# A change to a kernel

A Trainium2 kernel in raw Bass. Each change is traced through the code before it is run; then its result is given, and at the end why.

## The inputs

From the reference program:

~~~python
kernel_name = 'mk_cond_seq_d1_seqx_r2_a1fec1'
~~~

The reference program's inputs, by name, type and shape:

~~~text
x: float32 [32, 128, 512]
cond_1024: float32 [32, 512]
mask_BxSxSx11_ik0: int32 [32, 128, 128, 11]
L0_cond_W_self: float32 [512, 1024]
L0_cond_b_self: float32 [512]
L0_cond_w_bias: float32 [11]
L0_cond_b_bias: float32 []
L0_cond_Wq: float32 [2, 512, 512]
L0_cond_bq: float32 [2, 512]
L0_cond_Wk: float32 [2, 512, 512]
L0_cond_bk: float32 [2, 512]
L0_cond_Wout: float32 [2, 16, 32, 512]
L0_cond_bout: float32 [2, 512]
~~~

## The kernel

This version passes the check below. Parts that the changes do not touch are left out, as marked.

~~~python
from contextlib import ExitStack
import numpy as np
import concourse.bass as bass
from concourse import mybir
F32 = mybir.dt.float32
F32R = mybir.dt.float32r
I32 = mybir.dt.int32
ALU = mybir.AluOpType
ACT = mybir.ActivationFunctionType
AX_X = mybir.AxisListType.X
P = 128
NEG = -9000000000000000.0
def cond_gat_kernel(nc, xkT, xrT, xT, condT, member, adj, WvT, WqqT, b_self, w_bias, b_bias, WqT, bq, WkT, bk,
                    WoT, bout, v_dram, out):
    B, _, FC, N = xT.shape
    F = FC * P
    G, _, _, GB, R = xrT.shape
    L = w_bias.shape[1]
    M = N - R
    MP, DH, D = 32, 32, 2
    HP = F // (2 * DH)
    NB = N // 32
    TOK, REST, KT = GB * N, GB * R, B * M
    KH = KT // 2
    BH = B // 2
    KB = KT // P
    SCALE = float(1.0 / np.sqrt(DH))
    assert HP == 2 * FC and KT % P == 0 and 4 * MP == P and KH <= 512
    with ExitStack() as ctx:
        def sb(name, shape, dt=F32, where=ctx):
            return where.enter_context(nc.sbuf_tensor(name, shape, dt))
        def sem(name):
            return ctx.enter_context(nc.semaphore(name))
        wv_hi, wv_lo = sb("wv_hi", [P, FC, F], F32R), sb("wv_lo", [P, FC, F], F32R)
        kT = sb("kT", [P, HP, KT])
        sf_kv = sb("sf_kv", [P, FC, KT])
        cvec = sb("cvec", [P, F], F32R)
        onehot = sb("onehot", [P, KT], F32R)
        ones = sb("ones", [P, P])
        ind = sb("ind", [P, B])
        cond_sb = sb("cond_sb", [P, FC, P])
        bself_c, bq_c, bk_c = sb("bself_c", [P, FC]), sb("bq_c", [P, HP]), sb("bk_c", [P, HP])
# ... lines 43 to 49 left out
        comb_c = [sb(f"comb_c{k}", [P, NB * M]) for k in range(2)]
        comb = [sb(f"comb{k}", [P, GB, NB * M]) for k in range(2)]
# ... lines 52 to 61 left out
        with ExitStack() as first:
            kv_hi, kv_lo = sb("kv_hi", [P, FC, KT], F32R, first), sb("kv_lo", [P, FC, KT], F32R, first)
        qT = sb("qT", [P, HP, TOK])
        x_res = sb("x_res", [P, 2, FC, N])
        with ExitStack() as first:
            wk_hi, wk_lo = sb("wk_hi", [P, FC, 2 * F], F32R, first), sb("wk_lo", [P, FC, 2 * F], F32R, first)
        k_bd = sb("k_bd", [P, HP, GB, P])
        v_bd = sb("v_bd", [P, GB, HP, 2 * DH])
        with ExitStack() as first:
            v_out = [sb(f"v_out{k}", [P, 2 * F], F32, first)[:, 0:F] for k in range(2)]
        wT = [sb(f"wT{k}", [P, HP, N]) for k in range(2)]
        SLOTS = 10
        with ExitStack() as first:
            stage = [sb(f"stage{k}", [P, F], F32, first) for k in range(SLOTS)]
        s = [sb(f"s{k}", [P, HP * NB, 32]) for k in range(3)]
        w = [sb(f"w{k}", [P, HP * NB, 32]) for k in range(2)]
        psum = ctx.enter_context(nc.psum_tensor("psum", [P, 8, 512], F32))
        bank = [psum[:, k, :] for k in range(8)]
        aff = [psum[:, 3:5, :], psum[:, 5:7, :]]
        out_ps = bank[7]
        stage_full = [sem(f"stage_full{k}") for k in range(SLOTS)]
        xk_full = [sem(f"xk_full{c}") for c in range(FC + 1)]
        cond_full, small_full, bout_full = sem("cond_full"), sem("small_full"), sem("bout_full")
        raw_full = [sem(f"raw_full{k}") for k in range(2)]
        adj_full, comb_full = sem("adj_full"), [sem(f"comb_full{k}") for k in range(2)]
        v_out_free = [sem(f"v_out_free{k}") for k in range(2)]
        v_full = sem("v_full")
        xres_full = [sem(f"xres_full{k}") for k in range(2)]
        stored = [sem(f"stored{k}") for k in range(2)]
        ones_ready, onehot_zeroed = sem("ones_ready"), sem("onehot_zeroed")
        k_zeroed, v_zeroed, w_zeroed, w_preset = sem("k_zeroed"), sem("v_zeroed"), sem("w_zeroed"), sem("w_preset")
        w_rounded, w_split = sem("w_rounded"), sem("w_split")
        xk_rounded, xk_split = sem("xk_rounded"), sem("xk_split")
        xk_paired, xk_summed, kv_sums_done, kv_onehot = sem("xk_paired"), sem("xk_summed"), sem("kv_sums_done"), sem("kv_onehot")
        cond_done, cond_rounded, cond_split = sem("cond_done"), sem("cond_rounded"), sem("cond_split")
        bk_scaled = sem("bk_scaled")
        kv_mm, kv_kept, kv_rounded, kv_split = sem("kv_mm"), sem("kv_kept"), sem("kv_rounded"), sem("kv_split")
        key_mm, key_kept = sem("key_mm"), sem("key_kept")
        val_mm, val_kept = sem("val_mm"), sem("val_kept")
        x_rounded, x_split, x_paired, x_summed = sem("x_rounded"), sem("x_split"), sem("x_paired"), sem("x_summed")
        sums_done, onehot_done = sem("sums_done"), sem("onehot_done")
        sf_mm, sf_kept, sf_rounded, sf_split, kv_filled = sem("sf_mm"), sem("sf_kept"), sem("sf_rounded"), sem("sf_split"), sem("kv_filled")
        q_mm, q_kept = sem("q_mm"), sem("q_kept")
        kbd_done = sem("kbd_done")
        adj_step, comb_done = sem("adj_step"), sem("comb_done")
        aff_done, s_done, s_added, s_maxed, s_shifted, s_exped = (sem("aff_done"), sem("s_done"), sem("s_added"),
                                                                  sem("s_maxed"), sem("s_shifted"), sem("s_exped"))
        s_summed, s_inverted, w_done, wt_done = sem("s_summed"), sem("s_inverted"), sem("w_done"), sem("wt_done")
        pv_done, sf_added, result_done = sem("pv_done"), sem("sf_added"), sem("result_done")
        SMALLS = 6
        NKV, NKEY, NVAL = 2 * FC, 2 * HP, D * KB
        WV, WQQ, WK, WO, WQ = 0, 4, 8, 16, 24
        LOADS = 32
        def split_index(load):
            return load if load < WQQ else load - FC
        def key_unit(i):
            pair, k = divmod(i, 4)
            return 2 * pair + k % 2, k // 2
        def early_bank(u):
            return u % 6
        def early_freed(u):
            if u < NKV:
                return kv_rounded, u + 1
            if u < NKV + NKEY:
                return key_kept, u - NKV + 1
            return val_kept, u - NKV - NKEY + 1
        MAIN = [("sum", 0, 0)]
# ... lines 129 to 131 left out
        def main_bank(u):
            return bank[MAIN.index(u) % 3]
        def main_freed(u):
            kind, g, o = u
            if kind == "sum":
                return onehot_done, g + 1
            if kind == "self":
                return sf_rounded, g * FC + o + 1
            return q_kept, g * HP + o + 1
        block = ctx.enter_context(nc.Block())
        @block.sync
        def _(sp):
            def load_weight(i):
# ... lines 145 to 161 left out
                else:
                    half, c = divmod(i - WQ, FC)
                    src = WqT[c * P:(c + 1) * P, half * F:(half + 1) * F]
                sp.dma_start(stage[slot][:], src).then_inc(stage_full[slot], 16)
            def load_raw(g, h):
                if g > 0:
                    sp.wait_ge(x_split, (g - 1) * 2 + h + 1)
                    sp.wait_ge(x_paired, (g - 1) * 2 + h + 1)
                sp.dma_start(x_raw[:, h].rearrange("p c (b r) -> p c b r", b=2),
                             xrT[g, :, :, 2 * h:2 * h + 2, :]).then_inc(raw_full[h], 16)
            def load_adj(g, k):
                if g * 2 + k > 0:
                    sp.wait_ge(adj_step, (g * 2 + k - 1) * 5 + 3)
                sp.dma_start(adj_sb[:].rearrange("p a l -> p (a l)"), adj[g, k]).then_inc(adj_full, 16)
            def spread_comb(g, k):
                sp.wait_ge(comb_done, g * 2 + k + 1)
                if g > 1:
                    sp.wait_ge(s_added, (g - 1) * GB)
                for d in range(D):
                    for b2 in range(2):
                        for e in range(2):
                            dst, src = (2 * d + e) * MP, (2 * d + b2) * MP
                            sp.dma_start(comb[g % 2][dst:dst + MP, 2 * k + b2, :], comb_c[k][src:src + MP, :]
                                         ).then_inc(comb_full[g % 2], 16)
            def load_values(g):
                if g > 0:
                    sp.wait_ge(pv_done, g * GB)
                for d in range(D):
                    for e in range(2):
                        row = (2 * d + e) * MP
                        for b in range(GB):
                            at = (g * GB + b) * M
                            sp.dma_start(v_bd[row:row + M, b, :, e * DH:(e + 1) * DH],
                                         v_dram[at:at + M, d, :].rearrange("m (h f) -> m h f", h=HP)
                                         [:, :, e * DH:(e + 1) * DH]).then_inc(v_full, 16)
            def load_res(g, b):
                i = g * GB + b
                if i >= 2:
                    sp.wait_ge(stored[b % 2], i // 2 * 16)
                sp.dma_start(x_res[:, b % 2], xT[i]).then_inc(xres_full[b % 2], 16)
            def store(g, b):
                i = g * GB + b
                sp.wait_ge(result_done, i + 1)
                sp.dma_start(out[i], x_res[:, b % 2]).then_inc(stored[b % 2], 16)
            for c in range(FC):
                sp.dma_start(xk_raw[:, c, 0:KH], xkT[0, :, c, :]).then_inc(xk_full[c], 16)
                load_weight(WV + c)
            sp.dma_start(cond_sb[:], condT.rearrange("(c p) b -> p c b", p=P)).then_inc(cond_full, 16)
            for c in range(FC):
                load_weight(WQQ + c)
            sp.dma_start(xk_raw[:, :, KH:KT], xkT[1]).then_inc(xk_full[FC], 16)
            sp.dma_start(ind[:], member).then_inc(small_full, 16)
            sp.dma_start(bself_c[:], b_self).then_inc(small_full, 16)
# ... lines 215 to 229 left out
            spread_comb(0, 1)
            load_raw(1, 0)
            load_raw(1, 1)
            for i in range(NVAL):
                d, r = divmod(i, KB)
                sp.wait_ge(val_kept, i + 1)
                sp.dma_start(v_dram[r * P:(r + 1) * P, d, :], v_out[i % 2]).then_inc(v_out_free[i % 2], 16)
            load_res(0, 0)
            load_res(0, 1)
            sp.wait_ge(v_zeroed, 1)
            for d in range(D):
                for e in range(2):
                    row = (2 * d + e) * MP + M
                    sp.dma_start(v_bd[row:row + 1, :, :, e * DH:(e + 1) * DH].rearrange("o b h g -> o (b h) g"),
                                 bout[d, e:e + 1]).then_inc(bout_full, 16)
            for k in range(2):
                sp.wait_ge(v_out_free[k], 16 * (NVAL // 2))
            load_values(0)
            for g in range(G):
                if g > 0:
                    load_res(g, 0)
# ... lines 251 to 271 left out
        def _(pe):
            def three_pass(ps, a_hi, a_lo, b_hi, b_lo, ready=None, close=True):
                for c in range(FC):
                    if ready is not None:
                        ready(c)
                    nc.tensor.matmul(ps, a_hi(c), b_hi(c), start=(c == 0), stop=False)
                    nc.tensor.matmul(ps, a_hi(c), b_lo(c), start=False, stop=False)
                    mm = nc.tensor.matmul(ps, a_lo(c), b_hi(c), start=False, stop=(close and c == FC - 1))
                return mm
            def early(u):
                if u >= 6:
                    pe.wait_ge(*early_freed(u - 6))
                return bank[early_bank(u)]
            def kv_main(h, o, ready=None):
                cols, toks = slice(o * P, (o + 1) * P), slice(h * KH, (h + 1) * KH)
                three_pass(early(h * FC + o)[:, 0:KH], lambda c: wv_hi[:, c, cols], lambda c: wv_lo[:, c, cols],
                           lambda c: xk_hi[:, c, toks], lambda c: xk_lo[:, c, toks], ready, close=False)
            def kv_cond(h, o):
                if o == 0:
                    pe.wait_ge(cond_split, 1)
                    pe.wait_ge(kv_onehot, h + 1)
                nc.tensor.matmul(bank[early_bank(h * FC + o)][:, 0:KH], cvec[:, o * P:(o + 1) * P],
                                 onehot[:, h * KH:(h + 1) * KH], start=False, stop=True).then_inc(kv_mm, 1)
            def kv_sums(h):
                pe.wait_ge(xk_summed, h + 1)
                if h == 0:
                    pe.wait_ge(ones_ready, 1)
                else:
                    pe.wait_ge(kv_onehot, 1)
                nc.tensor.matmul(bank[6][:, 0:KH], ones[:], x_pair[:, 0:KH], start=True, stop=True
                                 ).then_inc(kv_sums_done, 1)
            def split_of(load):
                return lambda c: pe.wait_ge(w_split, split_index(load) + c + 1)
            def first_ready(c):
                pe.wait_ge(xk_split, c + 1)
                pe.wait_ge(w_split, split_index(WV) + c + 1)
            kv_main(0, 0, first_ready)
            kv_main(0, 1)
            kv_main(0, 2)
            kv_sums(0)
            pe.wait_ge(cond_full, 16)
            for c in range(FC):
                pe.wait_ge(stage_full[WQQ + c], 16)
                mm = nc.tensor.matmul(bank[7], cond_sb[:, c, :], stage[WQQ + c][:], start=(c == 0), stop=(c == FC - 1))
            mm.then_inc(cond_done, 1)
# ... lines 317 to 343 left out
            def fresh(u):
                i = MAIN.index(u)
                if i >= 3:
                    pe.wait_ge(*main_freed(MAIN[i - 3]))
                else:
                    last = max(v for v in range(NKV + NKEY + NVAL) if early_bank(v) == i)
                    pe.wait_ge(*early_freed(last))
                return main_bank(u)
            def sums(g):
                ps = fresh(("sum", g, 0))
                pe.wait_ge(x_summed, (g + 1) * 2)
                nc.tensor.matmul(ps[:, 0:REST], ones[:], x_sum[:], start=True, stop=True).then_inc(sums_done, 1)
            def self_features(g, o):
                ps = fresh(("self", g, o))[:, 0:REST]
                cols = slice(o * P, (o + 1) * P)
                if o == 0:
                    pe.wait_ge(x_split, (g + 1) * 2)
                three_pass(ps, lambda c: wv_hi[:, c, cols], lambda c: wv_lo[:, c, cols],
                           lambda c: x_hi[:, c, :], lambda c: x_lo[:, c, :], close=False)
                if o == 0:
                    pe.wait_ge(onehot_done, g + 1)
                nc.tensor.matmul(ps, cvec[:, cols], onehot[:, 0:REST], start=False, stop=True).then_inc(sf_mm, 1)
            def queries(g, o):
                ps = fresh(("query", g, o))
                cols = slice(o * P, (o + 1) * P)
                if o == 0:
                    pe.wait_ge(sf_split, (g + 1) * FC)
                three_pass(ps, lambda c: wq_hi[:, c, cols], lambda c: wq_lo[:, c, cols],
                           lambda c: sf_hi[:, c].rearrange("p b n -> p (b n)"),
                           lambda c: sf_lo[:, c].rearrange("p b n -> p (b n)"),
                           split_of(WQ + o // FC * FC) if g == 0 and o % FC == 0 else None).then_inc(q_mm, 1)
            def scores(g, b):
                i = g * GB + b
                if b == 0:
                    pe.wait_ge(kbd_done, (g + 1) * 4)
                    pe.wait_ge(q_kept, (g + 1) * HP)
                if i >= 2:
                    pe.wait_ge(s_done, i - 1)
                else:
                    pe.wait_ge(val_kept, NVAL)
                for hp in range(HP):
                    mm = nc.tensor.matmul(aff[b % 2][:, hp // 4, hp % 4 * N:(hp % 4 + 1) * N], k_bd[:, hp, b, :],
                                          qT[:, hp, b * N:(b + 1) * N], start=True, stop=True)
                mm.then_inc(aff_done, 1)
            def attend(g, b):
                i = g * GB + b
                pe.wait_ge(wt_done, i + 1)
                if b == 0:
                    pe.wait_ge(v_full, (g + 1) * 16 * 4 * GB)
                    if g == 0:
                        pe.wait_ge(bout_full, 64)
                if i > 0:
                    pe.wait_ge(sf_added, i)
                for hp in range(HP):
                    rows = slice(hp % 2 * 2 * DH, (hp % 2 + 1) * 2 * DH)
                    mm = nc.tensor.matmul(out_ps[rows, hp // 2 * N:(hp // 2 + 1) * N], v_bd[:, b, hp, :],
                                          wT[i % 2][:, hp, :], start=True, stop=True)
                mm.then_inc(pv_done, 1)
            sums(0)
            for o in range(FC):
                self_features(0, o)
            for o in range(HP - 1):
                queries(0, o)
# ... lines 407 to 434 left out
        def _(act):
            def round_weight(i):
                act.wait_ge(stage_full[i % SLOTS], (i // SLOTS + 1) * 16)
                nc.scalar.activation(weight_hi(i), stage[i % SLOTS][:], ACT.Copy).then_inc(w_rounded, 1)
            def weight_hi(i):
                if i < WQQ:
                    return wv_hi[:, i, :]
                if i < WO:
                    half, c = divmod(i - WK, FC)
                    return wk_hi[:, c, half * F:(half + 1) * F]
                if i < WQ:
                    return wo_hi[(i - WO) // FC][:, (i - WO) % FC, :]
                half, c = divmod(i - WQ, FC)
                return wq_hi[:, c, half * F:(half + 1) * F]
            def kv_out(u):
                h, o = divmod(u, FC)
                toks = slice(h * KH, (h + 1) * KH)
                act.wait_ge(kv_mm, u + 1)
                ps = bank[early_bank(u)][:, 0:KH]
                nc.scalar.activation(sf_kv[:, o, toks], ps, ACT.Identity, bias=bself_c[:, o:o + 1]).then_inc(kv_kept, 1)
                nc.scalar.activation(kv_hi[:, o, toks], ps, ACT.Identity, bias=bself_c[:, o:o + 1]).then_inc(kv_rounded, 1)
            def key_out(i):
                hp, h = key_unit(i)
                act.wait_ge(key_mm, i + 1)
                nc.scalar.activation(kT[:, hp, h * KH:(h + 1) * KH], bank[early_bank(NKV + i)][:, 0:KH], ACT.Identity,
                                     bias=bk_c[:, hp:hp + 1], scale=SCALE).then_inc(key_kept, 1)
            def value_out(i):
                act.wait_ge(val_mm, i + 1)
                if i >= 2:
                    act.wait_ge(v_out_free[i % 2], i // 2 * 16)
                nc.scalar.activation(v_out[i % 2], bank[early_bank(NKV + NKEY + i)], ACT.Copy).then_inc(val_kept, 1)
            def round_x(g, h):
                act.wait_ge(raw_full[h], (g + 1) * 16)
                if g > 0:
                    act.wait_ge(sf_mm, g * FC)
                nc.scalar.activation(x_hi[:, :, h * 2 * R:(h + 1) * 2 * R], x_raw[:, h], ACT.Copy).then_inc(x_rounded, 1)
            def fill_kv(g):
                src = sf_kv[:, :, g * GB * M:(g + 1) * GB * M].rearrange("p c (b m) -> p c b m", b=GB)
                if g == 0:
                    act.wait_ge(val_mm, NVAL)
                else:
                    act.wait_ge(q_mm, g * HP)
                if g > 1:
                    act.wait_ge(result_done, (g - 1) * GB)
                nc.scalar.activation(sf[g % 2][:, :, :, 0:M], src, ACT.Copy).then_inc(kv_filled, 1)
                nc.scalar.activation(sf_hi[:, :, :, 0:M], src, ACT.Copy).then_inc(kv_filled, 1)
            def self_out(g, o):
                act.wait_ge(sf_mm, g * FC + o + 1)
                ps = main_bank(("self", g, o))[:, 0:REST].rearrange("p (b r) -> p b r", b=GB)
                nc.scalar.activation(sf[g % 2][:, o, :, M:N], ps, ACT.Identity, bias=bself_c[:, o:o + 1]).then_inc(sf_kept, 1)
                nc.scalar.activation(sf_hi[:, o, :, M:N], ps, ACT.Identity, bias=bself_c[:, o:o + 1]).then_inc(sf_rounded, 1)
            def query_out(g, o):
                act.wait_ge(q_mm, g * HP + o + 1)
                if o == 0 and g > 0:
                    act.wait_ge(aff_done, g * GB)
                nc.scalar.activation(qT[:, o, :], main_bank(("query", g, o)), ACT.Identity, bias=bq_c[:, o:o + 1]
                                     ).then_inc(q_kept, 1)
            def place_keys(g):
                if g == 0:
                    act.wait_ge(k_zeroed, 1)
                else:
                    act.wait_ge(aff_done, g * GB)
                for j in range(4):
                    rows = slice(j * MP, (j + 1) * MP)
                    nc.scalar.activation(k_bd[rows, :, :, j * MP:j * MP + M],
                                         kT[rows, :, g * GB * M:(g + 1) * GB * M].rearrange("p h (b m) -> p h b m", b=GB),
                                         ACT.Copy).then_inc(kbd_done, 1)
            def exponent(g, b):
                i = g * GB + b
                act.wait_ge(s_shifted, i + 1)
                nc.scalar.activation(s[i % 3][:, :, 0:M], s[i % 3][:, :, 0:M], ACT.Exp).then_inc(s_exped, 1)
            for c in range(FC):
                act.wait_ge(xk_full[c], 16)
                nc.scalar.activation(xk_hi[:, c, 0:KH], xk_raw[:, c, 0:KH], ACT.Copy).then_inc(xk_rounded, 1)
                round_weight(WV + c)
            act.wait_ge(xk_full[FC], 16)
            nc.scalar.activation(xk_hi[:, :, KH:KT], xk_raw[:, :, KH:KT], ACT.Copy).then_inc(xk_rounded, 1)
            round_weight(WK)
            round_weight(WK + 1)
            act.wait_ge(cond_done, 1)
            nc.scalar.activation(cvec[:], bank[7], ACT.Copy).then_inc(cond_rounded, 1)
            round_weight(WK + 2)
            round_weight(WK + 3)
# ... lines 518 to 521 left out
            for u in range(FC, NKV):
                kv_out(u)
                if u < NKV - 1:
                    round_weight(WK + 5 + u - FC)
            act.wait_ge(bk_scaled, 1)
            for i in range(NKEY):
                key_out(i)
                if i % 2 == 0:
                    round_weight(WO + i // 2)
            round_x(0, 0)
            round_x(0, 1)
            for i in range(NVAL):
                value_out(i)
                if i < 8:
                    round_weight(WQ + i)
            place_keys(0)
            fill_kv(0)
            for o in range(FC):
                self_out(0, o)
            query_out(0, 0)
            query_out(0, 1)
            round_x(1, 0)
# ... lines 544 to 548 left out
            for g in range(G):
# ... lines 550 to 556 left out
                self_out(n, 1)
                exponent(g, 0)
                self_out(n, 2)
                exponent(g, 1)
                self_out(n, 3)
                exponent(g, 2)
                place_keys(n)
                query_out(n, 0)
                query_out(n, 1)
                exponent(g, 3)
                query_out(n, 2)
                query_out(n, 3)
                if n + 1 < G:
# ... lines 570 to 577 left out
        def _(dve):
            def split_weight(i):
                j = split_index(i)
                dve.wait_ge(w_rounded, j + 1)
                if i < WQQ:
                    lo, hi = wv_lo[:, i, :], wv_hi[:, i, :]
                elif i < WO:
                    half, c = divmod(i - WK, FC)
                    lo, hi = wk_lo[:, c, half * F:(half + 1) * F], wk_hi[:, c, half * F:(half + 1) * F]
                elif i < WQ:
                    lo, hi = wo_lo[(i - WO) // FC][:, (i - WO) % FC, :], wo_hi[(i - WO) // FC][:, (i - WO) % FC, :]
                else:
                    half, c = divmod(i - WQ, FC)
                    lo, hi = wq_lo[:, c, half * F:(half + 1) * F], wq_hi[:, c, half * F:(half + 1) * F]
                nc.vector.tensor_tensor(lo, stage[i % SLOTS][:], hi.bitcast(F32), ALU.subtract).then_inc(w_split, 1)
            def kv_mark(h):
                dve.wait_ge(kv_sums_done, h + 1)
                if h == 0:
                    dve.wait_ge(small_full, 16 * SMALLS)
                nc.vector.scalar_tensor_tensor(
                    out=onehot[:, h * KH:(h + 1) * KH].rearrange("p (b m) -> p b m", m=M),
                    in0=bank[6][:, 0:KH].rearrange("p (b m) -> p b m", m=M), scalar=0.0,
                    in1=ind[:, h * BH:(h + 1) * BH].unsqueeze(2).broadcast_to([P, BH, M]),
                    op0=ALU.not_equal, op1=ALU.mult).then_inc(kv_onehot, 1)
            def kv_low(u):
                h, o = divmod(u, FC)
                toks = slice(h * KH, (h + 1) * KH)
                dve.wait_ge(kv_rounded, u + 1)
                dve.wait_ge(kv_kept, u + 1)
                nc.vector.tensor_tensor(kv_lo[:, o, toks], sf_kv[:, o, toks], kv_hi[:, o, toks].bitcast(F32),
                                        ALU.subtract).then_inc(kv_split, 1)
            def combine(g, k):
                i = g * 2 + k
                if i >= 2:
                    dve.wait_ge(comb_full[(g - 1) % 2], ((g - 1) // 2 * 16 + (k + 1) * 8) * 16)
                dve.wait_ge(adj_full, (i + 1) * 16)
                nc.vector.tensor_reduce(count[:], adj_sb[:], AX_X, ALU.add).then_inc(adj_step, 1)
                dve.wait_ge(adj_step, i * 5 + 1)
                nc.vector.tensor_tensor(adj_sb[:].bitcast(F32), adj_sb[:],
                                        wb_r[:].unsqueeze(1).broadcast_to([P, NB * M, L]), ALU.mult).then_inc(adj_step, 1)
                dve.wait_ge(adj_step, i * 5 + 2)
                nc.vector.tensor_reduce(comb_c[k][:], adj_sb[:].bitcast(F32), AX_X, ALU.add).then_inc(adj_step, 1)
                nc.vector.tensor_scalar(count[:], count[:], 0.0, NEG, ALU.is_le, ALU.mult).then_inc(adj_step, 1)
                dve.wait_ge(adj_step, i * 5 + 4)
                nc.vector.scalar_tensor_tensor(out=comb_c[k][:], in0=comb_c[k][:], scalar=bb_r[:, 0:1], in1=count[:],
                                               op0=ALU.add, op1=ALU.add).then_inc(comb_done, 1)
                dve.wait_ge(comb_done, i + 1)
                dve.nop().then_inc(adj_step, 1)
            def mark(g):
                dve.wait_ge(sums_done, g + 1)
                if g > 0:
                    dve.wait_ge(sf_mm, g * FC)
                else:
                    dve.wait_ge(kv_mm, NKV)
                nc.vector.scalar_tensor_tensor(
                    out=onehot[:, 0:REST].rearrange("p (b r) -> p b r", b=GB),
                    in0=main_bank(("sum", g, 0))[:, 0:REST].rearrange("p (b r) -> p b r", b=GB), scalar=0.0,
                    in1=ind[:, g * GB:(g + 1) * GB].unsqueeze(2).broadcast_to([P, GB, R]),
                    op0=ALU.not_equal, op1=ALU.mult).then_inc(onehot_done, 1)
            def self_low(g, o):
                dve.wait_ge(sf_rounded, g * FC + o + 1)
                dve.wait_ge(kv_filled, (g + 1) * 2)
                nc.vector.tensor_tensor(sf_lo[:, o], sf[g % 2][:, o], sf_hi[:, o].bitcast(F32), ALU.subtract
                                        ).then_inc(sf_split, 1)
            def turn_scores(g, b):
                i = g * GB + b
                dve.wait_ge(aff_done, i + 1)
                if i >= 3:
                    dve.wait_ge(w_done, i - 2)
                else:
                    dve.wait_ge(w_split, LOADS - FC)
                nc.vector.transpose(s[i % 3][:].rearrange("p a m -> p (a m)"), aff[b % 2].rearrange("p a n -> p (a n)")
                                    ).then_inc(s_done, 1)
            def top(g, b):
                i = g * GB + b
                dve.wait_ge(s_added, i + 1)
                nc.vector.tensor_reduce(t_red[i % 3][:], s[i % 3][:, :, 0:M], AX_X, ALU.max).then_inc(s_maxed, 1)
            def total(g, b):
                i = g * GB + b
                dve.wait_ge(s_exped, i + 1)
                nc.vector.tensor_reduce(t_red[i % 3][:], s[i % 3][:, :, 0:M], AX_X, ALU.add).then_inc(s_summed, 1)
                dve.wait_ge(s_summed, i + 1)
                nc.vector.reciprocal(t_red[i % 3][:], t_red[i % 3][:]).then_inc(s_inverted, 1)
            def turn_weights(g, b):
                i = g * GB + b
                dve.wait_ge(w_done, i + 1)
                if i >= 2:
                    dve.wait_ge(pv_done, i - 1)
                else:
                    dve.wait_ge(v_out_free[i], 16 * (NVAL // 2))
                nc.vector.transpose(wT[i % 2][:].rearrange("p h n -> p (h n)"), w[i % 2][:].rearrange("p a m -> p (a m)")
                                    ).then_inc(wt_done, 1)
            def result(g, b):
                i = g * GB + b
                dve.wait_ge(pv_done, i + 1)
                own = sf[g % 2][:, :, b, :]
                nc.vector.tensor_tensor(own, out_ps.rearrange("p (c n) -> p c n", c=FC), own, ALU.add).then_inc(sf_added, 1)
                dve.wait_ge(sf_added, i + 1)
                dve.wait_ge(xres_full[b % 2], (i // 2 + 1) * 16)
                slot = x_res[:, b % 2]
                nc.vector.scalar_tensor_tensor(out=slot, in0=own, scalar=0.0, in1=slot, op0=ALU.max, op1=ALU.add
                                               ).then_inc(result_done, 1)
            for c in range(FC):
                split_weight(WV + c)
            dve.wait_ge(small_full, 16 * SMALLS)
            nc.vector.tensor_scalar(bk_c[:], bk_c[:], SCALE, None, ALU.mult).then_inc(bk_scaled, 1)
            kv_mark(0)
            dve.wait_ge(cond_rounded, 1)
            nc.vector.tensor_tensor(cvec[B:2 * B, :], bank[7][B:2 * B, :], cvec[B:2 * B, :].bitcast(F32), ALU.subtract
# ... lines 687 to 762 left out
        def _(pool):
            def x_low(g, h):
                cols = slice(h * 2 * R, (h + 1) * 2 * R)
                pool.wait_ge(x_rounded, g * 2 + h + 1)
                nc.gpsimd.tensor_tensor(x_lo[:, :, cols], x_raw[:, h], x_hi[:, :, cols].bitcast(F32), ALU.subtract
                                        ).then_inc(x_split, 1)
                pair = x_pair[:, 0:4 * R].rearrange("p (c t) -> p c t", c=2)
                i = g * 2 + h
                if i > 0:
                    pool.wait_ge(x_summed, i)
                else:
                    pool.wait_ge(kv_sums_done, 2)
                nc.gpsimd.tensor_tensor(pair, x_raw[:, h, 0:2], x_raw[:, h, 2:4], ALU.add).then_inc(x_paired, 1)
                pool.wait_ge(x_paired, i + 1)
                if g > 0:
                    pool.wait_ge(sums_done, g)
                nc.gpsimd.tensor_tensor(x_sum[:, cols], pair[:, 0], pair[:, 1], ALU.add).then_inc(x_summed, 1)
            def add_comb(g, b):
                i = g * GB + b
                pool.wait_ge(s_done, i + 1)
                if b == 0:
                    pool.wait_ge(comb_full[g % 2], (g // 2 + 1) * 16 * 16)
                view = s[i % 3][:, :, 0:M].rearrange("p (h q) m -> p h q m", h=HP)
                nc.gpsimd.tensor_tensor(
                    view, view,
                    comb[g % 2][:, b, :].rearrange("p (q m) -> p q m", q=NB).unsqueeze(1).broadcast_to([P, HP, NB, M]),
                    ALU.add).then_inc(s_added, 1)
            def shift(g, b):
                i = g * GB + b
                pool.wait_ge(s_maxed, i + 1)
                nc.gpsimd.tensor_tensor(s[i % 3][:, :, 0:M], s[i % 3][:, :, 0:M],
                                        t_red[i % 3][:].unsqueeze(2).broadcast_to([P, HP * NB, M]),
                                        ALU.subtract).then_inc(s_shifted, 1)
            def normalise(g, b):
                i = g * GB + b
                pool.wait_ge(s_inverted, i + 1)
                if i >= 2:
                    pool.wait_ge(wt_done, i - 1)
                nc.gpsimd.tensor_tensor(w[i % 2][:, :, 0:M], s[i % 3][:, :, 0:M],
                                        t_red[i % 3][:].unsqueeze(2).broadcast_to([P, HP * NB, M]),
                                        ALU.mult).then_inc(w_done, 1)
# ... lines 804 to 809 left out
            for h in range(2):
                cols = slice(h * KH, (h + 1) * KH)
                if h == 1:
                    pool.wait_ge(xk_rounded, FC + 1)
                    nc.gpsimd.tensor_tensor(xk_lo[:, :, cols], xk_raw[:, :, cols], xk_hi[:, :, cols].bitcast(F32),
                                            ALU.subtract).then_inc(xk_split, 1)
                    pool.wait_ge(kv_sums_done, 1)
                nc.gpsimd.tensor_tensor(pair, xk_raw[:, 0:2, cols], xk_raw[:, 2:4, cols], ALU.add).then_inc(xk_paired, 1)
                pool.wait_ge(xk_paired, h + 1)
                nc.gpsimd.tensor_tensor(pair[:, 0], pair[:, 0], pair[:, 1], ALU.add).then_inc(xk_summed, 1)
            x_low(0, 0)
            x_low(0, 1)
            pool.wait_ge(key_mm, NKEY)
            nc.gpsimd.memset(k_bd[:], 0.0).then_inc(k_zeroed, 1)
            nc.gpsimd.memset(v_bd[:], 0.0).then_inc(v_zeroed, 1)
            pool.wait_ge(w_split, LOADS - FC)
            for k in range(2):
                nc.gpsimd.memset(w[k][:], 0.0).then_inc(w_zeroed, 1)
            pool.wait_ge(w_zeroed, 2)
            for k in range(2):
                nc.gpsimd.memset(w[k][:, :, M:M + 1], 1.0).then_inc(w_preset, 1)
            pool.wait_ge(w_preset, 2)
            x_low(1, 0)
            x_low(1, 1)
# ... lines 834 to 850 left out
_GROUPS = 8
def kernel(**inputs):
# ... lines 853 to 865 left out
    Wout, bout = _np.asarray(inputs["L0_cond_Wout"]), _np.asarray(inputs["L0_cond_bout"])
    B, N, F = x.shape
    G, GB, M = _GROUPS, B // _GROUPS, 20
    D, L = Wq.shape[0], adj.shape[-1]
    FC, HP = F // 128, F // 64
    xT = x.reshape(B, N, FC, 128).transpose(0, 3, 2, 1)
    xk = x[:, :M].reshape(2, B // 2 * M, FC, 128).transpose(0, 3, 2, 1)
    xr = x[:, M:].reshape(G, GB, N - M, FC, 128).transpose(0, 4, 3, 1, 2)
    both = _np.stack([adj[:, :, :M, :], adj[:, :M, :, :].transpose(0, 2, 1, 3)], axis=1)
    both = both.reshape(G, 2, 2, D, N // 32, 32, M, L).transpose(0, 1, 3, 2, 5, 4, 6, 7)
    both = both.reshape(G, 2, 128, N // 32 * M * L)
    def by_pair(a):
        return a.reshape(D, HP, 2, 32).transpose(0, 2, 3, 1).reshape(128, HP)
    def pair_columns(a):
        return a.reshape(D, HP, 2, 32, F).transpose(4, 1, 0, 2, 3).reshape(F, D * F)
    member = _np.zeros((128, B), _np.float32)
    for _i in range(B):
        member[_i, _i] = member[B + _i, _i] = 1.0
    cond4 = _np.zeros((F, 128), _np.float32)
    cond4[:, :B] = cond.T
    cond4[:, B:2 * B] = cond.T
    bout2 = bout.reshape(D, 1, HP, 2, 32).transpose(0, 3, 1, 2, 4)
    bout2 = _np.broadcast_to(bout2, (D, 2, GB, HP, 32)).reshape(D, 2, GB * HP, 32)
    named = {
        "xkT": xk, "xrT": xr, "xT": xT, "condT": cond4, "member": member, "adj": both,
        "WvT": W_self[:, :F].T, "WqqT": W_self[:, F:].T,
        "b_self": b_self.reshape(FC, 128).T, "w_bias": w_bias.reshape(1, L), "b_bias": b_bias.reshape(1, 1),
        "WqT": pair_columns(Wq), "bq": by_pair(bq), "WkT": pair_columns(Wk), "bk": by_pair(bk),
        "WoT": Wout.reshape(D, F, F).transpose(0, 2, 1),
        "bout": bout2,
    }
    nc = _bacc.Bacc("TRN2", target_bir_lowering=False, num_devices=1, dynamic_dma_scratch_size=1024)
    arrays, args = {}, []
    for name, a in named.items():
        a = _np.ascontiguousarray(a)
        arrays[f"in_{name}_dram"] = a
        args.append(nc.dram_tensor(f"in_{name}_dram", a.shape, _mybir.dt.from_np(a.dtype), kind="ExternalInput").ap())
    args.append(nc.dram_tensor("v_dram", (B * M, D, F), _mybir.dt.float32, kind="Internal").ap())
    args.append(nc.dram_tensor("out_dram", xT.shape, _mybir.dt.float32, kind="ExternalOutput").ap())
    cond_gat_kernel(nc, *args)
    r = _run(nc, [arrays], core_ids=[0])
    return _np.ascontiguousarray(r.results[0]["out_dram"].transpose(0, 3, 2, 1)).reshape(B, N, F)
~~~

## The check

Each version is built for the chip and then run in the instruction-level simulator with its race detector on. The run must end, and the outputs must be finite and agree with the reference within bounds. A version can fail by a data race, a semaphore race, a deadlock, NaN or inf, wrong values, a read of memory that it has not written, or a refusal by the build. The simulator fills memory that was never written with NaN and refuses most reads of bytes that still belong to an earlier tile. The race detector takes semaphore waits and drains, with what follows from them, as order. Queue order serves between TensorE's matmuls and transposes, except in the row-tile case below; on another engine it does not order a compute instruction's write after an earlier compute instruction's read, whatever the distance. It also counts as data races, when nothing orders them, two engines on one PSUM bank and 32-partition quadrant, reads included; two matmuls from different row tiles of one tiling mode into one bank and quadrant; and two Pool instructions in which different Q7 cores both read or both write the same 16 partitions, the cores being counted from each operand's start partition. A wait on an engine's compute instruction covers its earlier compute instructions. Most reads of SBUF or PSUM bytes last written under another tensor's name are refused, padding included.

## Change 1, to the kernel above

~~~diff
--- before.py
+++ after.py
@@ -22,7 +22,6 @@
     NB = N // 32
     TOK, REST, KT = GB * N, GB * R, B * M
     KH = KT // 2
-    BH = B // 2
     KB = KT // P
     SCALE = float(1.0 / np.sqrt(DH))
     assert HP == 2 * FC and KT % P == 0 and 4 * MP == P and KH <= 512
@@ -65,7 +64,8 @@
         x_res = sb("x_res", [P, 2, FC, N])
         with ExitStack() as first:
             wk_hi, wk_lo = sb("wk_hi", [P, FC, 2 * F], F32R, first), sb("wk_lo", [P, FC, 2 * F], F32R, first)
-        k_bd = sb("k_bd", [P, HP, GB, P])
+        s = [sb(f"s{k}", [P, HP * NB, 32]) for k in range(3)]
+        spare = sb("spare", [P, 2 * F])
         v_bd = sb("v_bd", [P, GB, HP, 2 * DH])
         with ExitStack() as first:
             v_out = [sb(f"v_out{k}", [P, 2 * F], F32, first)[:, 0:F] for k in range(2)]
@@ -73,7 +73,6 @@
         SLOTS = 10
         with ExitStack() as first:
             stage = [sb(f"stage{k}", [P, F], F32, first) for k in range(SLOTS)]
-        s = [sb(f"s{k}", [P, HP * NB, 32]) for k in range(3)]
         w = [sb(f"w{k}", [P, HP * NB, 32]) for k in range(2)]
         psum = ctx.enter_context(nc.psum_tensor("psum", [P, 8, 512], F32))
         bank = [psum[:, k, :] for k in range(8)]
@@ -88,8 +87,8 @@
         v_full = sem("v_full")
         xres_full = [sem(f"xres_full{k}") for k in range(2)]
         stored = [sem(f"stored{k}") for k in range(2)]
-        ones_ready, onehot_zeroed = sem("ones_ready"), sem("onehot_zeroed")
-        k_zeroed, v_zeroed, w_zeroed, w_preset = sem("k_zeroed"), sem("v_zeroed"), sem("w_zeroed"), sem("w_preset")
+        ones_ready, bank_zeroed = sem("ones_ready"), sem("bank_zeroed")
+        v_zeroed, w_zeroed, w_preset = sem("v_zeroed"), sem("w_zeroed"), sem("w_preset")
         w_rounded, w_split = sem("w_rounded"), sem("w_split")
         xk_rounded, xk_split = sem("xk_rounded"), sem("xk_split")
         xk_paired, xk_summed, kv_sums_done, kv_onehot = sem("xk_paired"), sem("xk_summed"), sem("kv_sums_done"), sem("kv_onehot")
@@ -102,7 +101,6 @@
         sums_done, onehot_done = sem("sums_done"), sem("onehot_done")
         sf_mm, sf_kept, sf_rounded, sf_split, kv_filled = sem("sf_mm"), sem("sf_kept"), sem("sf_rounded"), sem("sf_split"), sem("kv_filled")
         q_mm, q_kept = sem("q_mm"), sem("q_kept")
-        kbd_done = sem("kbd_done")
         adj_step, comb_done = sem("adj_step"), sem("comb_done")
         aff_done, s_done, s_added, s_maxed, s_shifted, s_exped = (sem("aff_done"), sem("s_done"), sem("s_added"),
                                                                   sem("s_maxed"), sem("s_shifted"), sem("s_exped"))
@@ -177,23 +175,23 @@
                 sp.wait_ge(comb_done, g * 2 + k + 1)
                 if g > 1:
                     sp.wait_ge(s_added, (g - 1) * GB)
-                for d in range(D):
-                    for b2 in range(2):
-                        for e in range(2):
-                            dst, src = (2 * d + e) * MP, (2 * d + b2) * MP
-                            sp.dma_start(comb[g % 2][dst:dst + MP, 2 * k + b2, :], comb_c[k][src:src + MP, :]
-                                         ).then_inc(comb_full[g % 2], 16)
+                for b2 in range(2):
+                    for e in range(2):
+                        sp.dma_start(comb[g % 2][e * 2 * MP:(e + 1) * 2 * MP, 2 * k + b2, :],
+                                     comb_c[k][b2 * 2 * MP:(b2 + 1) * 2 * MP, :]).then_inc(comb_full[g % 2], 16)
+            def v_slot(e, d, odd):
+                row = (2 * (e ^ odd) + d) * MP
+                return v_bd[row:row + MP].rearrange("p b (h q) f -> p (b h) q f", q=2)[:, :, odd, e * DH:(e + 1) * DH]
             def load_values(g):
                 if g > 0:
                     sp.wait_ge(pv_done, g * GB)
                 for d in range(D):
                     for e in range(2):
-                        row = (2 * d + e) * MP
-                        for b in range(GB):
-                            at = (g * GB + b) * M
-                            sp.dma_start(v_bd[row:row + M, b, :, e * DH:(e + 1) * DH],
-                                         v_dram[at:at + M, d, :].rearrange("m (h f) -> m h f", h=HP)
-                                         [:, :, e * DH:(e + 1) * DH]).then_inc(v_full, 16)
+                        for odd in range(2):
+                            sp.dma_start(v_slot(e, d, odd)[0:M],
+                                         v_dram[d, e, odd].rearrange("(m b) c -> m b c", b=B)
+                                         [:, g * GB:(g + 1) * GB, :].rearrange("m b (h f) -> m (b h) f", f=DH)
+                                         ).then_inc(v_full, 16)
             def load_res(g, b):
                 i = g * GB + b
                 if i >= 2:
@@ -233,15 +231,15 @@
             for i in range(NVAL):
                 d, r = divmod(i, KB)
                 sp.wait_ge(val_kept, i + 1)
-                sp.dma_start(v_dram[r * P:(r + 1) * P, d, :], v_out[i % 2]).then_inc(v_out_free[i % 2], 16)
+                sp.dma_start(v_dram[d, :, :, r * P:(r + 1) * P, :].rearrange("e q p c -> p (e q) c"),
+                             v_out[i % 2].rearrange("p (k c) -> p k c", k=4)).then_inc(v_out_free[i % 2], 16)
             load_res(0, 0)
             load_res(0, 1)
             sp.wait_ge(v_zeroed, 1)
             for d in range(D):
                 for e in range(2):
-                    row = (2 * d + e) * MP + M
-                    sp.dma_start(v_bd[row:row + 1, :, :, e * DH:(e + 1) * DH].rearrange("o b h g -> o (b h) g"),
-                                 bout[d, e:e + 1]).then_inc(bout_full, 16)
+                    for odd in range(2):
+                        sp.dma_start(v_slot(e, d, odd)[M:M + 1], bout[d, e, odd:odd + 1]).then_inc(bout_full, 16)
             for k in range(2):
                 sp.wait_ge(v_out_free[k], 16 * (NVAL // 2))
             load_values(0)
@@ -296,6 +294,7 @@
                 pe.wait_ge(xk_summed, h + 1)
                 if h == 0:
                     pe.wait_ge(ones_ready, 1)
+                    pe.wait_ge(bank_zeroed, 1)
                 else:
                     pe.wait_ge(kv_onehot, 1)
                 nc.tensor.matmul(bank[6][:, 0:KH], ones[:], x_pair[:, 0:KH], start=True, stop=True
@@ -375,29 +374,31 @@
             def scores(g, b):
                 i = g * GB + b
                 if b == 0:
-                    pe.wait_ge(kbd_done, (g + 1) * 4)
                     pe.wait_ge(q_kept, (g + 1) * HP)
                 if i >= 2:
                     pe.wait_ge(s_done, i - 1)
                 else:
                     pe.wait_ge(val_kept, NVAL)
                 for hp in range(HP):
-                    mm = nc.tensor.matmul(aff[b % 2][:, hp // 4, hp % 4 * N:(hp % 4 + 1) * N], k_bd[:, hp, b, :],
-                                          qT[:, hp, b * N:(b + 1) * N], start=True, stop=True)
+                    cols = slice(hp // 2 * N, (hp // 2 + 1) * N)
+                    for j in range(4):
+                        to = (j ^ (hp % 2 * 2)) * MP
+                        mm = nc.tensor.matmul(aff[b % 2][to:to + M, hp % 2, cols], kT[j * MP:(j + 1) * MP, hp, i * M:(i + 1) * M],
+                                              qT[j * MP:(j + 1) * MP, hp, b * N:(b + 1) * N], start=True, stop=True)
                 mm.then_inc(aff_done, 1)
             def attend(g, b):
                 i = g * GB + b
                 pe.wait_ge(wt_done, i + 1)
                 if b == 0:
-                    pe.wait_ge(v_full, (g + 1) * 16 * 4 * GB)
+                    pe.wait_ge(v_full, (g + 1) * 16 * 8)
                     if g == 0:
-                        pe.wait_ge(bout_full, 64)
+                        pe.wait_ge(bout_full, 16 * 8)
                 if i > 0:
                     pe.wait_ge(sf_added, i)
                 for hp in range(HP):
                     rows = slice(hp % 2 * 2 * DH, (hp % 2 + 1) * 2 * DH)
                     mm = nc.tensor.matmul(out_ps[rows, hp // 2 * N:(hp // 2 + 1) * N], v_bd[:, b, hp, :],
-                                          wT[i % 2][:, hp, :], start=True, stop=True)
+                                          wT[i % 2][:, hp % 2 * (HP // 2) + hp // 2, :], start=True, stop=True)
                 mm.then_inc(pv_done, 1)
             sums(0)
             for o in range(FC):
@@ -456,8 +457,9 @@
             def key_out(i):
                 hp, h = key_unit(i)
                 act.wait_ge(key_mm, i + 1)
-                nc.scalar.activation(kT[:, hp, h * KH:(h + 1) * KH], bank[early_bank(NKV + i)][:, 0:KH], ACT.Identity,
-                                     bias=bk_c[:, hp:hp + 1], scale=SCALE).then_inc(key_kept, 1)
+                dst = kT[:, hp, :].rearrange("p (b m) -> p m b", m=M)[:, h * (M // 2):(h + 1) * (M // 2), :]
+                nc.scalar.activation(dst, bank[early_bank(NKV + i)][:, 0:KH].rearrange("p (m b) -> p m b", b=B),
+                                     ACT.Identity, bias=bk_c[:, hp:hp + 1], scale=SCALE).then_inc(key_kept, 1)
             def value_out(i):
                 act.wait_ge(val_mm, i + 1)
                 if i >= 2:
@@ -469,7 +471,7 @@
                     act.wait_ge(sf_mm, g * FC)
                 nc.scalar.activation(x_hi[:, :, h * 2 * R:(h + 1) * 2 * R], x_raw[:, h], ACT.Copy).then_inc(x_rounded, 1)
             def fill_kv(g):
-                src = sf_kv[:, :, g * GB * M:(g + 1) * GB * M].rearrange("p c (b m) -> p c b m", b=GB)
+                src = sf_kv[:].rearrange("p c (m b) -> p c b m", b=B)[:, :, g * GB:(g + 1) * GB, :]
                 if g == 0:
                     act.wait_ge(val_mm, NVAL)
                 else:
@@ -489,16 +491,6 @@
                     act.wait_ge(aff_done, g * GB)
                 nc.scalar.activation(qT[:, o, :], main_bank(("query", g, o)), ACT.Identity, bias=bq_c[:, o:o + 1]
                                      ).then_inc(q_kept, 1)
-            def place_keys(g):
-                if g == 0:
-                    act.wait_ge(k_zeroed, 1)
-                else:
-                    act.wait_ge(aff_done, g * GB)
-                for j in range(4):
-                    rows = slice(j * MP, (j + 1) * MP)
-                    nc.scalar.activation(k_bd[rows, :, :, j * MP:j * MP + M],
-                                         kT[rows, :, g * GB * M:(g + 1) * GB * M].rearrange("p h (b m) -> p h b m", b=GB),
-                                         ACT.Copy).then_inc(kbd_done, 1)
             def exponent(g, b):
                 i = g * GB + b
                 act.wait_ge(s_shifted, i + 1)
@@ -534,7 +526,6 @@
                 value_out(i)
                 if i < 8:
                     round_weight(WQ + i)
-            place_keys(0)
             fill_kv(0)
             for o in range(FC):
                 self_out(0, o)
@@ -560,7 +551,6 @@
                 exponent(g, 1)
                 self_out(n, 3)
                 exponent(g, 2)
-                place_keys(n)
                 query_out(n, 0)
                 query_out(n, 1)
                 exponent(g, 3)
@@ -595,9 +585,9 @@
                 if h == 0:
                     dve.wait_ge(small_full, 16 * SMALLS)
                 nc.vector.scalar_tensor_tensor(
-                    out=onehot[:, h * KH:(h + 1) * KH].rearrange("p (b m) -> p b m", m=M),
-                    in0=bank[6][:, 0:KH].rearrange("p (b m) -> p b m", m=M), scalar=0.0,
-                    in1=ind[:, h * BH:(h + 1) * BH].unsqueeze(2).broadcast_to([P, BH, M]),
+                    out=onehot[:, h * KH:(h + 1) * KH].rearrange("p (m b) -> p m b", b=B),
+                    in0=bank[6][:, 0:KH].rearrange("p (m b) -> p m b", b=B), scalar=0.0,
+                    in1=ind[:].unsqueeze(1).broadcast_to([P, M // 2, B]),
                     op0=ALU.not_equal, op1=ALU.mult).then_inc(kv_onehot, 1)
             def kv_low(u):
                 h, o = divmod(u, FC)
@@ -609,7 +599,7 @@
             def combine(g, k):
                 i = g * 2 + k
                 if i >= 2:
-                    dve.wait_ge(comb_full[(g - 1) % 2], ((g - 1) // 2 * 16 + (k + 1) * 8) * 16)
+                    dve.wait_ge(comb_full[(g - 1) % 2], ((g - 1) // 2 * 8 + (k + 1) * 4) * 16)
                 dve.wait_ge(adj_full, (i + 1) * 16)
                 nc.vector.tensor_reduce(count[:], adj_sb[:], AX_X, ALU.add).then_inc(adj_step, 1)
                 dve.wait_ge(adj_step, i * 5 + 1)
@@ -677,6 +667,7 @@
                 slot = x_res[:, b % 2]
                 nc.vector.scalar_tensor_tensor(out=slot, in0=own, scalar=0.0, in1=slot, op0=ALU.max, op1=ALU.add
                                                ).then_inc(result_done, 1)
+            nc.vector.memset(bank[6], 0.0).then_inc(bank_zeroed, 1)
             for c in range(FC):
                 split_weight(WV + c)
             dve.wait_ge(small_full, 16 * SMALLS)
@@ -781,7 +772,7 @@
                 i = g * GB + b
                 pool.wait_ge(s_done, i + 1)
                 if b == 0:
-                    pool.wait_ge(comb_full[g % 2], (g // 2 + 1) * 16 * 16)
+                    pool.wait_ge(comb_full[g % 2], (g // 2 + 1) * 8 * 16)
                 view = s[i % 3][:, :, 0:M].rearrange("p (h q) m -> p h q m", h=HP)
                 nc.gpsimd.tensor_tensor(
                     view, view,
@@ -820,7 +811,6 @@
             x_low(0, 0)
             x_low(0, 1)
             pool.wait_ge(key_mm, NKEY)
-            nc.gpsimd.memset(k_bd[:], 0.0).then_inc(k_zeroed, 1)
             nc.gpsimd.memset(v_bd[:], 0.0).then_inc(v_zeroed, 1)
             pool.wait_ge(w_split, LOADS - FC)
             for k in range(2):
@@ -869,29 +859,29 @@
     D, L = Wq.shape[0], adj.shape[-1]
     FC, HP = F // 128, F // 64
     xT = x.reshape(B, N, FC, 128).transpose(0, 3, 2, 1)
-    xk = x[:, :M].reshape(2, B // 2 * M, FC, 128).transpose(0, 3, 2, 1)
+    xk = x[:, :M].transpose(1, 0, 2).reshape(2, M // 2 * B, FC, 128).transpose(0, 3, 2, 1)
     xr = x[:, M:].reshape(G, GB, N - M, FC, 128).transpose(0, 4, 3, 1, 2)
     both = _np.stack([adj[:, :, :M, :], adj[:, :M, :, :].transpose(0, 2, 1, 3)], axis=1)
-    both = both.reshape(G, 2, 2, D, N // 32, 32, M, L).transpose(0, 1, 3, 2, 5, 4, 6, 7)
+    both = both.reshape(G, 2, 2, D, N // 32, 32, M, L).transpose(0, 1, 2, 3, 5, 4, 6, 7)
     both = both.reshape(G, 2, 128, N // 32 * M * L)
     def by_pair(a):
-        return a.reshape(D, HP, 2, 32).transpose(0, 2, 3, 1).reshape(128, HP)
+        return a.reshape(D, HP, 2, 32).transpose(2, 0, 3, 1).reshape(128, HP)
     def pair_columns(a):
-        return a.reshape(D, HP, 2, 32, F).transpose(4, 1, 0, 2, 3).reshape(F, D * F)
+        return a.reshape(D, HP, 2, 32, F).transpose(4, 1, 2, 0, 3).reshape(F, D * F)
     member = _np.zeros((128, B), _np.float32)
     for _i in range(B):
         member[_i, _i] = member[B + _i, _i] = 1.0
     cond4 = _np.zeros((F, 128), _np.float32)
     cond4[:, :B] = cond.T
     cond4[:, B:2 * B] = cond.T
-    bout2 = bout.reshape(D, 1, HP, 2, 32).transpose(0, 3, 1, 2, 4)
-    bout2 = _np.broadcast_to(bout2, (D, 2, GB, HP, 32)).reshape(D, 2, GB * HP, 32)
+    bout2 = bout.reshape(D, 1, HP // 2, 2, 2, 32).transpose(0, 4, 3, 1, 2, 5)
+    bout2 = _np.broadcast_to(bout2, (D, 2, 2, GB, HP // 2, 32)).reshape(D, 2, 2, GB * HP // 2, 32)
     named = {
         "xkT": xk, "xrT": xr, "xT": xT, "condT": cond4, "member": member, "adj": both,
         "WvT": W_self[:, :F].T, "WqqT": W_self[:, F:].T,
         "b_self": b_self.reshape(FC, 128).T, "w_bias": w_bias.reshape(1, L), "b_bias": b_bias.reshape(1, 1),
         "WqT": pair_columns(Wq), "bq": by_pair(bq), "WkT": pair_columns(Wk), "bk": by_pair(bk),
-        "WoT": Wout.reshape(D, F, F).transpose(0, 2, 1),
+        "WoT": Wout.reshape(D, HP // 2, 2, 2, 32, F).transpose(0, 5, 3, 2, 1, 4).reshape(D, F, F),
         "bout": bout2,
     }
     nc = _bacc.Bacc("TRN2", target_bir_lowering=False, num_devices=1, dynamic_dma_scratch_size=1024)
@@ -900,7 +890,7 @@
         a = _np.ascontiguousarray(a)
         arrays[f"in_{name}_dram"] = a
         args.append(nc.dram_tensor(f"in_{name}_dram", a.shape, _mybir.dt.from_np(a.dtype), kind="ExternalInput").ap())
-    args.append(nc.dram_tensor("v_dram", (B * M, D, F), _mybir.dt.float32, kind="Internal").ap())
+    args.append(nc.dram_tensor("v_dram", (D, 2, 2, B * M, F // 4), _mybir.dt.float32, kind="Internal").ap())
     args.append(nc.dram_tensor("out_dram", xT.shape, _mybir.dt.float32, kind="ExternalOutput").ap())
     cond_gat_kernel(nc, *args)
     r = _run(nc, [arrays], core_ids=[0])
~~~

### Trace

1. Hunks in order.
- BH is dropped.
- `s` moves ahead of `v_bd`, `spare` is added and `k_bd` goes; `w` alone now follows `stage`.
- `onehot_zeroed`, `k_zeroed`, `kbd_done` go; `bank_zeroed` comes.
- spread_comb: 4 DMAs of 64 partitions instead of 8 of 32.
- v_slot is new; load_values and the bout loads use it, 8 DMAs each; the v_dram store has a new layout.
- kv_sums waits on `bank_zeroed`.
- scores: 32 matmuls on 32-row tiles; attend: new counts and wT index.
- key_out and fill_kv: token order (m b). place_keys is removed.
- kv_mark: (m b) views. combine and add_comb: new counts.
- DVE memset of bank[6]; Pool memset of k_bd removed.
- Host: xk, both, by_pair, pair_columns, bout2, WoT, v_dram shape.

2. Sizes. G=8, M=20; with four `[P, FC, N]` blocks filling banks (`hp % 4 * N` up to 512), N=128, NB=4. F=512 gives FC=4, HP=8. GB=4 agrees with the old 16-DMA comb count, so B=32, KT=640, KH=320, NVAL=10, NKV=8, NKEY=16.

3. Space and aliases. wk_hi and wk_lo take 16 KiB each. Over the first 16 KiB stood k_bd (8·4·128·4 = 16384 bytes); now s is 3·4096 = 12288 and spare 4096, again 16384. v_bd, v_out and wT keep their addresses. Stage is 10·2048 = 20480; w is 8192 within it, so the peak does not grow.

4. Does s overwrite live wk_hi? Its first writer is `nc.vector.transpose(s[i % 3]...)`, after `dve.wait_ge(aff_done, i + 1)`. The PE raised that after all key matmuls, and those had waited on the weight splits, so the ACT writes and DVE reads of wk_hi are covered. The transpose writes the whole 32 columns of every block, so no old-name byte is read. `spare` is never accessed.

5. Does w overwrite live stage slots 0 to 3? The memset follows `pool.wait_ge(w_split, LOADS - FC)` = 28, all splits, each behind its w_rounded. The PE's direct reads use slots 4 to 7. Closed.

6. Scores, tile positions. hp=0: j=0..3 write quadrants 0..3 of the first bank from row tiles 0..3. hp=1: `to = (j ^ 2) * MP`, so row tiles 0,1,2,3 write quadrants 2,3,0,1 of the second bank. hp=7 repeats hp=1 at columns 384:512. In every bank and quadrant exactly one row tile writes, for all b. Starts are 0/32/64/96, which the Trainium skill's TensorE page accepts, and M=20 stays inside a quadrant. Different row tiles do share a bank, in different quadrants; the checker's rule is per bank and quadrant. Each matmul is its own group, so cleared bits harm nothing.

7. Does `mm.then_inc(aff_done, 1)` on the last of 32 cover the others? The Trainium skill's TensorE page says matmuls across tiles complete in program order and a single increment on the last is sound. Reuse of aff at i=2 waits s_done 1, at i=31 s_done 30: the read of i−2. Initial use waits val_kept 10, covering the early matmuls and readers of banks 3 to 5.

8. The transpose reads rows 20..31 of each quadrant, which scores does not write. Who wrote them? Value units are u=24..33, banks 0,1,2,3,4,5,0,1,2,3, all 512 columns, so banks 3, 4, 5 are finite. Bank 6 gets only columns 0:320 from kv_sums; 320:512 would be NaN, but `nc.vector.memset(bank[6], 0.0)` fills them. It is fp32 to PSUM on VectorE, legal. kv_sums(0) waits bank_zeroed, and later accesses follow through it. kv_mark's last read of bank 6 precedes kv_cond's wait on kv_onehot 2. The garbage lands in s[..., 20:32], never read.

9. Removed kbd_done: who orders kT for the PE? `pe.wait_ge(q_kept, (g + 1) * HP)` is on ACT instructions later than every key_out. query_out(n, 0) itself waits aff_done n·4, so qT stays guarded without place_keys.

10. Key order. key_out half h carries m = 10h..10h+9 with 32 batches each; dst is "p m b" over (b m), shape [128,10,32], as the source. Scores reads i·20..i·20+19: batch i. The host gives xk as (m b), halves of 320. Correct.

11. Rows. by_pair and pair_columns now give partition 64e+32d+f, so j=2e+d. Quadrant q holds d=q&1 and e=(q>>1)^odd. v_slot's row `(2 * (e ^ odd) + d) * MP` is the same map. The score block for hp is `hp % 2 * 4 + hp // 2`, exactly attend's wT index.

12. Values. WoT columns become (e q h f); v_out splits k=(e q), c=(h f)=128; v_dram is [d,e,q,(m b),128]. A load takes m=0..19, b=4g..4g+3, giving [20,16,32]. v_slot merges b (step 512) and h (4·128), also [20,16,32]. Partition steps stay in dim 0. bout2 gives [D,e,q,16,32]; row M receives [1,16,32]. Counts: 2·2·2=8, waits 128(g+1) and 128. Zero off-blocks survive because the DMAs touch only their own slot; v_zeroed is waited first.

13. comb. The host now orders (b2, d); source rows b2·64+32d, destination e·64+32d, in both quadrants of each d. For odd hp d is still q&1, so one comb serves both. Per g 8 DMAs: add_comb waits (g//2+1)·128; at g=7, 512 from four uses. combine at g=1,k=0 waits 64, g=7,k=1 waits (3·8+8)·16=512. Could increments of k=1 meet the k=0 wait? That depends on whether DVE has by then learned of both batches, through `add_comb`'s wait for the full count and `s_added`, which rests on DVE's left-out order; the ratio is unchanged, each batch being halved alike.

14. kv_mark: onehot [128,10,32] against ind broadcast [128,10,32], batch innermost, matching kv_cond's columns. fill_kv reads sf_kv with steps 640, 1, 32 to [128,4,4,20], three free dims. Its writes and reads are ordered through val_mm. Self tokens keep the old layout.

15. Names. k_bd, k_zeroed, place_keys, BH and onehot_zeroed have no remaining printed use; left-out lines are unchanged and cannot be inspected.

16. Deadlock? The memset is DVE's first instruction and waits for nothing. The Pool only loses work. No cycle appears.

17. Weighing: no fault found. The riskiest access is the transpose's read of unwritten rows and of bank 6 columns 320:512, closed by the memset and `pe.wait_ge(bank_zeroed, 1)`; next is the row-tile placement, closed by the `j ^ (hp % 2 * 2)` map with `hp % 2` as bank. A pass is forecast.

Verdict before the run: it passes the check (chance of passing: 85 in 100).

### Result

The version passed the check.

## Why change 1 passed

A near version failed with a data race:

~~~text
RaceCondition: Single-core race (core 0)
WRITE(wk_lo) without proper synchronization with prior op READ(stage0) which is Activation instruction #13, but this WRITE is only synchronized with Activation instructions through #12.
Prior Instruction I-3762 : ACT Activation wait:S[stage_full0]>=32 out=[dt.float32r@wk_hi_set+2048:[[4096, 128], [1, 512]]] in=[dt.float32@stage0_set:[[512, 128], [1, 512]], 0, 1, 0] func=ActivationFunctionType.Copy  update:S[w_rounded]++1
[cut]
~~~

From that version to this one:

~~~diff
--- before.py
+++ after.py
@@ -65,4 +65,6 @@
         with ExitStack() as first:
             wk_hi, wk_lo = sb("wk_hi", [P, FC, 2 * F], F32R, first), sb("wk_lo", [P, FC, 2 * F], F32R, first)
+        s = [sb(f"s{k}", [P, HP * NB, 32]) for k in range(3)]
+        spare = sb("spare", [P, 2 * F])
         v_bd = sb("v_bd", [P, GB, HP, 2 * DH])
         with ExitStack() as first:
@@ -72,5 +74,4 @@
         with ExitStack() as first:
             stage = [sb(f"stage{k}", [P, F], F32, first) for k in range(SLOTS)]
-        s = [sb(f"s{k}", [P, HP * NB, 32]) for k in range(3)]
         w = [sb(f"w{k}", [P, HP * NB, 32]) for k in range(2)]
         psum = ctx.enter_context(nc.psum_tensor("psum", [P, 8, 512], F32))
@@ -87,5 +88,5 @@
         xres_full = [sem(f"xres_full{k}") for k in range(2)]
         stored = [sem(f"stored{k}") for k in range(2)]
-        ones_ready, onehot_zeroed = sem("ones_ready"), sem("onehot_zeroed")
+        ones_ready, bank_zeroed = sem("ones_ready"), sem("bank_zeroed")
         v_zeroed, w_zeroed, w_preset = sem("v_zeroed"), sem("w_zeroed"), sem("w_preset")
         w_rounded, w_split = sem("w_rounded"), sem("w_split")
@@ -294,4 +295,5 @@
                 if h == 0:
                     pe.wait_ge(ones_ready, 1)
+                    pe.wait_ge(bank_zeroed, 1)
                 else:
                     pe.wait_ge(kv_onehot, 1)
@@ -666,4 +668,5 @@
                 nc.vector.scalar_tensor_tensor(out=slot, in0=own, scalar=0.0, in1=slot, op0=ALU.max, op1=ALU.add
                                                ).then_inc(result_done, 1)
+            nc.vector.memset(bank[6], 0.0).then_inc(bank_zeroed, 1)
             for c in range(FC):
                 split_weight(WV + c)
~~~

The easiest place to break was where `stage` starts once `k_bd` is gone. Per partition, `wk_hi` and `wk_lo` take 16384 bytes each, 32768 together. The later tensors reuse that space.

In this version the three `s` tiles take 12288 bytes, `spare` takes 4096, `v_bd` takes 8192 and the two `wT` tiles take 8192. That is 32768, so `stage0` begins exactly where `wk_lo` ends. Without `spare` it would begin 4096 bytes earlier (not run).

The near version has neither tensor before `v_bd`. There `stage0` starts at 16384, on `wk_lo[:, 0, 0:512]`.

I-3762 is ACT's rounding of load `WK + 2`, reading `stage0` at its second fill. The other access is a write of `wk_lo`, likely DVE's `split_weight(WK)`. The cut message does not name it. ACT #12 is, by the printed order, the `cvec` copy that DVE awaits through `cond_rounded`, so #13 is unordered with that write. The two were never meant to share bytes.

The deciding rule comes from the message: overlapping accesses on two engines, at least one of them a write, need semaphore order. The starting kernel got its distance from the 16384-byte `k_bd`. `s` itself is safe over `wk_hi`, because `turn_scores` waits for `aff_done`.

On a chip. No chip run of this version is shown, and a pass in the simulator leaves that open.

The trace in hindsight. The forecast was right. Step 3 decided it: `s` plus `spare` again make 16384 bytes, so `v_bd`, `v_out` and `wT` keep their addresses. It did not compare `stage` with the end of `wk_lo`, the place where the near version failed, and step 17 ranked other accesses as riskiest. The result settles, for the simulator, that the row-tile map raises no race, the bank 6 memset and the comb counts. Step 13 left DVE's order before `combine` open, and step 15 left unseen uses of removed names open; both rested on left-out lines.

To carry over. When a change removes or moves a tensor in a stack-like allocation, recompute the start of every later tensor and compare it with buffers of closed scopes that are still in use while the later one is written or read.
